# A change to a kernel

A Trainium2 kernel in raw Bass. Each change is traced through the code before it is run; then its result is given, and at the end why.

## The inputs

From the reference program:

~~~python
kernel_name = 'mk_macaron_d2_jaxref_r8_38a9f0'
~~~

The reference program's inputs, by name, type and shape:

~~~text
L0_attn_x: float32 [4, 512, 128]
L0_attn_w_attn: float32 [256, 128]
L0_attn_b_attn: float32 [256]
L0_attn_w_k2: float32 [128, 128]
L0_attn_b_k2: float32 [128]
L0_attn_w_proj: float32 [128, 128]
L0_attn_b_proj: float32 [128]
L0_ffn_W1: float32 [512, 128]
L0_ffn_b1: float32 [512]
L0_ffn_W2: float32 [128, 512]
L0_ffn_b2: float32 [128]
L1_attn_W_attn: float32 [128, 384]
L1_attn_b_attn: float32 [384]
L1_attn_W_proj: float32 [128, 128]
L1_attn_b_proj: float32 [128]
L1_ffn_Wr: float32 [128, 8]
L1_ffn_W1: float32 [8, 128, 512]
L1_ffn_W2: float32 [8, 512, 128]
~~~

## The kernel

This version passes the check below. Parts that the changes do not touch are left out, as marked.

~~~python
from contextlib import ExitStack
import numpy as np
import concourse.bass as bass
from concourse import mybir
F32 = mybir.dt.float32
F32R = mybir.dt.float32r
BF16 = mybir.dt.bfloat16
I32 = mybir.dt.int32
ALU = mybir.AluOpType
ACT = mybir.ActivationFunctionType
AX = mybir.AxisListType
P = 128
D = 128
B, T = 4, 512
NT = T // P
H, HD = 16, 8
HL = 4
NS = H // HL
VW = 32
FF = 512
NF = FF // P
E, CAP = 8, B * T // 8
LG = 256
FE = 512
NG = CAP // P
NTOK = B * T
LN_EPS = 1e-5
DEN_EPS = 1e-6
SCALE = 1.0 / np.sqrt(HD)
MA_SCALE = SCALE * 0.02
NPAIR = NT * (NT + 1) // 2
# ... lines 32 to 34 left out
def constants():
    p = np.arange(P)[:, None]
    f = np.arange(P)[None, :]
    parts = {
# ... lines 39 to 47 left out
        "down": np.broadcast_to(np.tile(np.arange(E, 0, -1.0), NT), (P, NT * E)),
        "slot_base": np.broadcast_to(np.tile(CAP * np.arange(E), NT), (P, NT * E)),
# ... lines 50 to 58 left out
var_eps rstd normed xt_mm xt_ready ffn_h ffn_act ffn_out ffn_base ffn_x x_in
qkv_mm proj_evac split_hi split_lo q_kept k_kept q_stacked k_stacked ma_q ma_k1 ma_k2 ma_k ma_hi ma_lo
mq_kept mk_kept mq_stacked mk_stacked ka_t_mm ka_tok v_aug smax_mm smax_red max_red max_t max_t_evac
max_rows st_mm exp_done pv_mm y_evac y_t rcp y_norm v_next err err_pad ma_mm ma_masked kv_mm kv_evac
ym_mm yar_mm yar_evac y_sum proj_mm attn_base attn_x x_kept
# ... lines 64 to 70 stand in the diff
          l1_w, l1_bv, l1_wp, l1_bp, wr, mw1, mw2, consts, out):
    ctx = ExitStack()
    with ctx:
        def sb(name, shape, dt=F32):
            return ctx.enter_context(nc.sbuf_tensor("sb_" + name, shape, dt))
# ... lines 76 to 80 left out
        pair = [psum(f"pair{i}", [P, 2, 512]) for i in range(2)]
        accum = [psum(f"accum{i}", [P, 512]) for i in range(2)]
        turn = [psum(f"turn{i}", [P, 512]) for i in range(2)]
# ... lines 84 to 88 left out
        def const(name):
            a, b = CONST_COLS[name]
            return cst[:, a:b]
        ident = const("ident")
# ... lines 93 to 103 left out
        l1w = sb("l1w", [P, 3 * D])
        l1wp = sb("l1wp", [P, D])
        wr_sb = sb("wr", [P, E])
        cols = sb("cols", [P, NF + 6])
        rows = sb("rows", [P, 4, D])
        x0 = sb("x0", [P, NT, D])
        x1 = sb("x1", [P, NT, D])
        x_base = sb("x_base", [P, NT, D])
        xa = sb("xa", [P, NT, D])
        xb = sb("xb", [P, NT, D])
        xn = [sb(f"xn{i}", [P, NT, D]) for i in range(3)]
        xnT = sb("xnT", [P, T])
        h_act = sb("h_act", [P, NF, T])
# ... lines 117 to 120 left out
        qf = sb("qf", [P, T])
        kf = sb("kf", [P, T])
        tmp = sb("tmp", [P, T])
        yT = sb("yT", [P, T])
        qs = sb("qs", [P, 2, T], F32R)
        ks = sb("ks", [P, 2, T], F32R)
        qaf = sb("qaf", [P, T])
        kaf = sb("kaf", [P, T])
        ka_tok = sb("ka_tok", [P, NT, D])
        with nc.sbuf_tensor("sb_k_pad", [P, H, T], F32R) as k_pad:
# ... lines 131 to 136 left out
        v_aug = sb("v_aug", [P, NT, H, VW])
        e_pad = sb("e_pad", [P, NT, H, VW])
        v_next = sb("v_next", [P, NT, D])
        err = v_next
        work = sb("work", [P, 4, 2, 512])
        y_ar = sb("y_ar", [P, NT, D])
        y_tmp = [sb(f"y_tmp{i}", [P, T]) for i in range(2)]
        kv = sb("kv", [P, NT - 1, D])
        kv1 = v_next[:].rearrange("p t d -> p (t d)")
# ... lines 146 to 148 left out
        rcp = sb("rcp", [P, NT * H])
        r8 = [sb(f"r8_{i}", [P, NT, E]) for i in range(6)]
        r1 = [sb(f"r1_{i}", [P, NT]) for i in range(9)]
        onehot_bf = sb("onehot_bf", [P, NT, E], BF16)
        carry = sb("carry", [P, E])
        spare = sb("spare", [P, NT])
# ... lines 155 to 160 stand in the diff
        yg = spent[:, 2:NT, NG * D:2 * NG * D].rearrange("p n (g d) -> p n g d", d=D)
        def dram(name, shape):
            return nc.dram_tensor(name, shape, F32, kind="Internal").ap()
        q_scr = dram("q_scr", [H, 4, HD, T])
# ... lines 165 to 176 left out
        def stk_rows(buf, hl, n):
            return buf[VW * hl:VW * hl + n].bitcast(F32)
        def bc(ap, n):
            return ap.unsqueeze(1).broadcast_to([P, n, ap.shape[1]])
# ... lines 181 to 187 stand in the diff
        block = ctx.enter_context(nc.Block())
        @block.sync
        def _(sp):
# ... lines 191 to 210 left out
            for hl in range(HL):
                r = VW * hl + 3 * HD
                dst = k_pad[r:r + 1].rearrange("r (s h) t -> r s h t", s=NS)[:, :, hl, :].bitcast(F32)
# ... lines 214 to 261 left out
                sp.dma_start(tile_rows(x_scr, b), xb[:]).then_inc(s["x_kept"], 16)
# ... lines 263 to 273 left out
            def experts(m):
                sp.wait_ge(s["scattered"], 16 * NT * B * (m + 1))
                for e in range(E):
# ... lines 277 to 279 left out
                    src = xe_scr[e * CAP:(e + 1) * CAP].rearrange("(g p) d -> p g d", p=P)
                    sp.dma_start(xg[:, n % 4], src).then_inc(xg_loaded[n % 4], 16)
# ... lines 282 to 284 left out
                answer(m, E - 1)
            def answer(m, e):
                n = E * m + e
                sp.wait_ge(s["ye_evac"], n + 1)
# ... lines 289 to 309 stand in the diff
                sp.wait_ge(s["x_kept"], 32 * B + 16)
                sp.dma_start(xa[:], tile_rows(x_scr, b)).then_inc(s["x_back"], 16)
                hold(sp, s["mixed"], NT * (B + b) + NT)
                sp.dma_start(tile_rows(out, b), xb[:]).then_inc(s["out_done"], 16)
# ... lines 314 to 317 left out
            sp.wait_ge(s["scattered"], 16 * NT * B * 2)
        @block.gpsimd
        def _(pool):
# ... lines 321 to 336 left out
            def rsqrt(r):
                hold(pool, s["moments"], NT * r + NT)
                pool.tensor_scalar(ve[:], mv[:, :, 1], LN_EPS, None, ALU.add).then_inc(s["var_eps"], 1)
                pool.wait_ge(s["var_eps"], r + 1)
                pool.tensor_tensor(rstd[:], ve[:], const("minus_half"), ALU.pow).then_inc(s["rstd"], 1)
            def add_bias(r, x, row, done):
                pool.wait_ge(s["normed"], NT * r + NT)
                pool.tensor_tensor(x[:], x[:], bc(rows[:, row, :], NT), ALU.add).then_inc(done, 1)
            def low(n, full, parts, sem, value):
                pool.wait_ge(sem, value)
                pool.tensor_tensor(parts[:, 1, :], full[:], parts[:, 0, :].bitcast(F32), ALU.subtract).then_inc(n, 1)
            def scatter(r):
                hold(pool, s["rank_j"], r + 1)
                pool.wait_ge(s["pad_zero"], 80)
                for t in range(NT):
                    pool.indirect_dma_start(xe_scr, bass.IndirectOffsetOnAxis(ap=slot[:, t:t + 1], axis=0),
                                            xn[2][:, t, :], None).then_inc(s["scattered"], 16)
            def gather(r, ready):
                for kept in ye_kept:
                    pool.wait_ge(kept, ready)
# ... lines 357 to 368 stand in the diff
                pool.tensor_copy(v_aug[:].rearrange("p t h v -> p (t h) v")[:, :, 0:HD],
                                 xn[1][:].rearrange("p t (h d) -> p (t h) d", d=HD)).then_inc(s["v_aug"], 1)
            def features(b):
# ... lines 372 to 386 stand in the diff
                rsqrt(2 * f)
                add_bias(2 * f, xa, 0, s["ffn_base"])
                if ahead:
# ... lines 390 to 418 stand in the diff
        def _(act):
            def xt(r):
                act.wait_ge(s["xt_mm"], r + 1)
                act.copy(xnT[:], turn[1][:]).then_inc(s["xt_ready"], 1)
            def gelu(f, fb, banks):
                act.wait_ge(s["ffn_h"], NF * f + fb + 1)
                act.activation(h_act[:, fb, :], banks[fb % len(banks)][:], ACT.Gelu,
                               bias=cols[:, fb:fb + 1]).then_inc(s["ffn_act"], 1)
            def router_exp(r):
                act.wait_ge(s["lg_sub"], r + 1)
                act.activation(r8[1][:], r8[0][:], ACT.Exp).then_inc(s["lg_exp"], 1)
            act.wait_ge(s["bias_prep"], 4)
            def front(step, b):
# ... lines 432 to 448 left out
            def features(b):
                act.wait_ge(s["ma_q"], b + 1)
                act.wait_ge(s["q_kept"], 48 * b + 48)
                act.copy(qs[:, 0, :], qaf[:]).then_inc(s["ma_hi"], 1)
                act.wait_ge(s["ma_k"], b + 1)
                act.wait_ge(s["k_kept"], 48 * b + 48)
                act.copy(ks[:, 0, :], kaf[:]).then_inc(s["ma_hi"], 1)
                act.wait_ge(s["ka_t_mm"], b + 1)
                act.copy(ka_tok[:].rearrange("p t d -> p (t d)"), turn[0][:]).then_inc(s["ka_tok"], 1)
# ... lines 458 to 491 left out
            act.wait_ge(s["scattered"], 16 * NT * B)
            def relu_experts(m):
                for e in range(E):
                    n = E * m + e
                    act.wait_ge(s["xg_t"], n + 1)
                    act.copy(y_tmp[n % 2][:, 0:CAP], turn[n % 2][:, 0:CAP]).then_inc(s["xg_evac"], 1)
# ... lines 498 to 525 stand in the diff
            dve.sem_inc(s["x_kept"], 16)
            dve.sem_inc(s["out_done"], 16)
            dve.wait_ge(s["loaded"], 16 * LOADS)
            w2_flat = w2[:].rearrange("p f d -> p (f d)")
            for i, w in enumerate((w1[:], w2_flat)):
                dve.tensor_reduce(wst[:, i:i + 1], w, AX.X, ALU.add, apply_absolute_value=True).then_inc(s["w_abs"], 1)
            dve.wait_ge(s["w_sum"], 1)
            dve.tensor_scalar(wst[:, 2:4], turn[0][:, 0:2], 1.0 / (FF * D), 1e-8, ALU.mult, ALU.max).then_inc(s["w_scale"], 1)
            dve.wait_ge(s["w_scale"], 1)
            dve.tensor_scalar(wst[:, 4:6], wst[:, 2:4], 0.5, None, ALU.mult).then_inc(s["w_half"], 1)
            dve.tensor_scalar(wst[:, 6:8], wst[:, 2:4], -0.5, None, ALU.mult).then_inc(s["w_half"], 1)
# ... lines 537 to 546 left out
            def moments(r, x):
                for t in range(NT):
                    dve.bn_stats(stats[:, t, :], x[:, t, :]).then_inc(s["stats"], 1)
                hold(dve, s["stats"], NT * r + NT)
                for t in range(NT):
                    dve.bn_aggr(mv[:, t, :], stats[:, t, :]).then_inc(s["moments"], 1)
            def normalise(r, x, dst):
                dve.wait_ge(s["rstd"], r + 1)
                for t in range(NT):
                    dve.tensor_scalar(dst[:, t, :], x[:, t, :], mv[:, t, 0:1], rstd[:, t:t + 1],
                                      ALU.subtract, ALU.mult).then_inc(s["normed"], 1)
            def norm(r, x, dst):
                moments(r, x)
                normalise(r, x, dst)
            def flat(a):
                return a[:].rearrange("p t d -> p (t d)")
# ... lines 563 to 568 left out
            def route(r, b):
# ... lines 570 to 612 left out
                dve.tensor_copy(slot_all[:, bass.ds(b * NT, NT)], slot[:]).then_inc(s["rank_i"], 1)
                dve.tensor_scalar(spare[:], spare[:], float(T), None, ALU.add).then_inc(s["rank_b"], 1)
# ... lines 615 to 619 left out
            def front_mid(b):
                f = ffn_of_front(b)
                ffn_x(f, x0, x1)
                moments(2 * f + 1, x1)
# ... lines 624 to 632 stand in the diff
                dve.reciprocal(kaf[:], tmp[:]).then_inc(s["ma_k"], 1)
            def maxima(b, first, last):
                for n in range(first, last):
                    hs, i = n // (NPAIR // 2), 2 * (n % (NPAIR // 2))
# ... lines 637 to 660 left out
            def batch(b, ahead):
# ... lines 662 to 669 left out
                if ahead:
                    dve.wait_ge(s["v_next"], 32 * b + 32)
                    normalise(2 * ffn_of_front(b + 1) + 1, x1, xn[1])
                answers_out(b, 2)
                if ahead:
                    split_hi(b + 1, 0)
                answers_divide(b, 2)
                if ahead:
# ... lines 678 to 683 stand in the diff
                        dve.wait_ge(s["ym_mm"], NT * b + (n - 4) // 2 + 1)
                    dve.tensor_tensor(work[:, n % 4].rearrange("p a (h q) -> p (a h) q", h=HL),
                                      pair[n % 2][:].rearrange("p a (h q) -> p (a h) q", h=HL),
                                      bc(const("key_before"), 2 * HL), ALU.mult).then_inc(s["ma_masked"], 1)
                    if n % 2 == 1 and n // 2 < NT - 1:
                        dve.wait_ge(s["kv_mm"], (NT - 1) * b + n // 2 + 1)
                        dve.tensor_tensor(kv[:, n // 2, :], turn[0][:, 0:D], const("same_head"), ALU.mult).then_inc(s["kv_evac"], 1)
                dve.wait_ge(s["ym_mm"], NT * b + NT)
                dve.wait_ge(s["yar_evac"], b + 1)
                dve.scalar_tensor_tensor(out=yT[:], in0=accum[0][:], scalar=SCALE, in1=y_tmp[0][:],
                                         op0=ALU.mult, op1=ALU.add).then_inc(s["y_sum"], 1)
                if ahead:
                    maxima(b + 1, 0, 1)
                f = ffn_of_tail(b)
                dve.wait_ge(s["proj_mm"], b + 1)
                dve.wait_ge(s["attn_base"], b + 1)
                dve.tensor_tensor(flat(xa), accum[1][:], flat(x_base), ALU.add).then_inc(s["attn_x"], 1)
# ... lines 701 to 707 stand in the diff
                dve.wait_ge(s["x_kept"], 16 * b + 16)
                ffn_x(f, xa, xb)
                moments(2 * f + 1, xb)
                if ahead:
                    maxima(b + 1, 12, 13)
                else:
                    dve.wait_ge(s["scattered"], 16 * NT * b)
# ... lines 715 to 718 left out
                route(b, b)
            front_in(0)
            front_mid(0)
# ... lines 722 to 728 stand in the diff
                batch(b, True)
            batch(B - 1, False)
            def relu_experts(m):
                for e in range(E):
                    n = E * m + e
                    dve.wait_ge(s["h_mm"], n + 1)
                    dve.tensor_scalar(work[:, n % 2, 1, :], pair[n % 2][:, 1, :], 0.0, None, ALU.max).then_inc(s["h_relu_v"], 1)
                    dve.wait_ge(s["ye_mm"], n + 1)
# ... lines 737 to 800 stand in the diff
                return pe.matmul(dst, lhsT, rhs, start=start, stop=stop, skip_group_check=True)
            def tile(a, t):
                return a[:, t * P:(t + 1) * P]
            def turn_tiles(dst, src):
# ... lines 805 to 807 left out
            def xt(r, x):
                pe.wait_ge(s["normed"], NT * r + NT)
                turn_tiles(turn[1], x).then_inc(s["xt_mm"], 1)
# ... lines 811 to 824 left out
            def route(r, ln):
                pe.wait_ge(s["xt_ready"], ln + 1)
                for t in range(NT):
                    last = mm(accum[0][:, LG + t * E:LG + (t + 1) * E], tile(xnT, t), wr_sb[:])
                last.then_inc(s["lg_mm"], 1)
                pe.wait_ge(s["top_onehot"], r + 1)
                for t in range(NT):
                    dst = accum[0][:, t * E:(t + 1) * E]
                    mm(dst, before_bf[:], onehot_bf[:, t, :], stop=t == 0)
                    for before in range(t):
                        mm(dst, ones_bf[:], onehot_bf[:, before, :], start=False, stop=before == t - 1)
                for t in range(NT):
                    last = mm(accum[0][:, NT * E:NT * E + E], ones_bf[:], onehot_bf[:, t, :], start=t == 0, stop=t == NT - 1)
                last.then_inc(s["rank_mm"], 1)
                pe.wait_ge(s["rank_c"], 2 * r + 2)
# ... lines 840 to 843 left out
            def front(step, b):
# ... lines 845 to 851 left out
                elif step == 7:
                    pe.wait_ge(s["xt_ready"], 2 * f + 2)
                    mm(accum[1][:], tile(wqk, 0), xnT[:]).then_inc(s["qkv_mm"], 1)
                elif step == 8:
                    mm(turn[1][:], tile(wqk, 1), xnT[:]).then_inc(s["qkv_mm"], 1)
# ... lines 857 to 863 stand in the diff
                last.then_inc(s["ka_t_mm"], 1)
            pairs = [(qt, kt) for qt in range(NT) for kt in range(qt + 1)]
            def max_scores(b, first, last_n):
# ... lines 867 to 869 left out
                for n in range(first, last_n):
                    hs, i = n // (NPAIR // 2), 2 * (n % (NPAIR // 2))
                    if n >= 2:
                        pe.wait_ge(s["smax_red"], NS * NPAIR // 2 * b + n - 1)
                    for a in range(2):
                        qt, kt = pairs[i + a]
                        dst = pair[n % 2][:, a, :]
# ... lines 877 to 886 left out
            def batch(b, ahead):
                def scores(n):
                    hs, kt = n // NT, n % NT
                    w = T - P * kt
                    for pr in range(2):
                        u = 2 * n + pr
                        if u >= 2:
                            pe.wait_ge(s["exp_done"], 2 * NS * NT * b + u - 1)
                        for a in range(2):
                            dst = pair[u % 2][:, a, :]
                            mm(dst[:, 0:w], tile(k_pad[:, HL * hs + 2 * pr + a, :], kt), q_stk[:, hs, kt * P:T], stop=False)
                            last = mm(dst[:, 0:P], ident_bf[:], add_k_bf[:], start=False)
                        last.then_inc(s["st_mm"], 1)
                def answers(n):
                    hs, kt = n // NT, n % NT
                    w = T - P * kt
                    pe.wait_ge(s["exp_done"], 2 * NS * NT * b + 2 * n + 2)
                    if kt == 0 and hs >= 1:
                        pe.wait_ge(s["y_evac"], NS * b + hs)
                    for hl in range(HL):
                        last = mm(accum[0][VW * hl:VW * hl + VW, kt * P:T], v_aug[:, kt, HL * hs + hl, :],
                                  work[:, 2 * (n % 2) + hl // 2, hl % 2, 0:w], start=kt == 0, stop=kt == NT - 1)
                    last.then_inc(s["pv_mm"], 1)
# ... lines 910 to 928 left out
                def ma_scores(t):
                    for pr in range(2):
# ... lines 931 to 933 left out
                        for a in range(2):
                            hs = 2 * pr + a
# ... lines 936 to 938 left out
                def ma_answers(t):
                    dst = tile(accum[0], t)
# ... lines 941 to 944 left out
                    for hl in range(HL):
                        for hs in range(NS):
                            last = mm(accum[0][VW * hs:VW * hs + VW, t * P:(t + 1) * P], e_pad[:, t, HL * hs + hl, :],
                                      tile(work[:, (2 * t + hs // 2) % 4, hs % 2, :], hl),
                                      start=t == 0 and hl == 0, stop=hl == HL - 1)
                    last.then_inc(s["ym_mm"], 1)
                pe.wait_ge(s["mq_stacked"], 64 * b + 64)
# ... lines 952 to 959 stand in the diff
                        if t:
                            pe.wait_ge(s["kv_evac"], (NT - 1) * b + t)
                        mm(turn[0][:, 0:D], ka_tok[:, t, :], err[:, t, :], start=t == 0, stop=True).then_inc(s["kv_mm"], 1)
# ... lines 963 to 966 left out
                turn_tiles(turn[1], y_ar).then_inc(s["yar_mm"], 1)
# ... lines 968 to 970 left out
                for t in range(NT):
                    last = mm(tile(accum[1], t), tile(yT, t), wp[:])
# ... lines 973 to 979 stand in the diff
                    pe.wait_ge(s["ka_tok"], b + 2)
                for i in range(NF + 1):
                    ffn_step(f, i, TAIL_BANKS)
                    if ahead:
                        max_scores(b + 1, 4 + 2 * i, 6 + 2 * i)
                xt(2 * f + 1, xn[2])
                if ahead:
                    max_scores(b + 1, 14, NS * NPAIR // 2)
                    max_turn(b + 1)
# ... lines 989 to 995 stand in the diff
            max_turn(0)
            with pe.Fori(0, B - 1) as b:
                batch(b, True)
            batch(B - 1, False)
            def experts(m):
# ... lines 1001 to 1027 left out
                for e in range(E):
                    if e + 1 < E:
                        up(e + 1)
# ... lines 1031 to 1054 stand in the diff
                            pe.wait_ge(s["l1_masked"], 2 * NT * b + n - 1)
                        for a in range(2):
                            hs = 2 * pr + a
# ... lines 1058 to 1064 stand in the diff
                        pe.wait_ge(s["l1_yev"], NT * b + t)
                    for hs in range(NS):
                        if t:
                            mm(tile(accum[0], hs), tile(kv1, hs), tile(qaf, t), stop=False)
                        for hl in range(HL):
# ... lines 1070 to 1096 stand in the diff
    import concourse.bacc as _bacc
    from concourse import mybir as _mybir
# ... lines 1099 to 1123 left out
~~~

## The check

Each version is built for the chip and then run in the instruction-level simulator with its race detector on. The run must end, and the outputs must be finite and agree with the reference within bounds. A version can fail by a data race, a semaphore race, a deadlock, NaN or inf, wrong values, a read of memory that it has not written, or a refusal by the build. The simulator fills memory that was never written with NaN and refuses most reads of bytes that still belong to an earlier tile.

## Change 1, to the kernel above

~~~diff
--- before.py
+++ after.py
@@ -64,7 +64,7 @@
 lg_mm lg_max lg_sub lg_exp top_eq top_cand top_max top_onehot top_sum top_p rank_mm rank_a rank_b rank_c
 rank_d rank_e rank_f rank_g rank_h rank_i rank_j scattered
 xg0 xg1 xg2 xg3 xg_t xg_evac h_mm h_relu_a h_relu_v ye_mm ye_evac ye_kept0 ye_kept1
-gate_in idx_in gathered x_back mixed l1_mm l1_relu l1_min l1_exp l1_feat l1_hi l1_lo l1_v
+gate_in idx_in gathered x_back mixed l1_mm l1_z l1_min l1_exp l1_feat l1_hi l1_lo l1_v l1_vaug l1_qaf
 l1_kt l1_ktok l1_qkept l1_kkept l1_qstk l1_kstk l1_s l1_masked l1_kv l1_kvev l1_y l1_yev l1_yt l1_den l1_rcp l1_yn
 l1_y1t l1_y1ev l1_out l1_base l1_x out_done consts_bf bias_prep""".split()
 def build(nc, x_in, bias_cols, w_attn_t, w_k2_t, w_proj_t, b_proj, w1_t, w2_t, b2,
@@ -155,6 +155,8 @@
         slot = sb("slot", [P, NT], I32)
         slot_all = sb("slot_all", [P, NTOK // P], I32)
         gate_all = sb("gate_all", [P, NTOK // P])
+        slot_in = sb("slot_in", [P, NT], I32)
+        q_feat, v_new = h_act[:, 0, :], h_act[:, 1, :]
         spent = e_pad[:].rearrange("p t h v -> p t (h v)")
         xg = spent[:, :, 0:NG * D].rearrange("p n (g d) -> p n g d", d=D)
         ye = spent[:, 0:2, NG * D:2 * NG * D].rearrange("p n (g d) -> p n g d", d=D)
@@ -181,7 +183,11 @@
         def ffn_of_front(b):
             return 0 if isinstance(b, int) and b == 0 else 2 * b - 1
         def ffn_of_tail(b):
-            return 2 * B - 1 if isinstance(b, int) else 2 * b + 2
+            return 2 * B - 1 if isinstance(b, int) and b == B - 1 else 2 * b + 2
+        def norm_of_entry(b):
+            return 4 * B + ffn_of_front(b)
+        def norm_of_exit(b):
+            return 4 * B + ffn_of_tail(b)
         def hold(eng, sem, value):
             eng.wait_ge(sem, value)
             eng.sem_inc(s["held"], 1)
@@ -289,21 +295,32 @@
                 dst = ye_scr[e * CAP:(e + 1) * CAP].rearrange("(g p) d -> p g d", p=P)
                 sp.dma_start(dst, ye[:, n % 2]).then_inc(ye_kept[n % 2], 16)
             experts(0)
-            with sp.Fori(0, B) as b:
-                sp.wait_ge(s["x_kept"], 16 * B + 16)
+            def x_in_again(b):
                 sp.dma_start(xa[:], tile_rows(x_scr, b)).then_inc(s["x_back"], 16)
-                sp.wait_ge(s["l1_lo"], 2 * b + 1)
+            def stack_l1(b):
+                hold(sp, s["l1_lo"], 2 * b + 1)
                 stack(qs, mq_scr, s["l1_qkept"], (0, 1, 0))
-                sp.wait_ge(s["l1_lo"], 2 * b + 2)
+                hold(sp, s["l1_lo"], 2 * b + 2)
                 stack(ks, mk_scr, s["l1_kkept"], (0, 0, 1))
-                sp.wait_ge(s["l1_qkept"], 48 * b + 48)
+                hold(sp, s["l1_qkept"], 48 * b + 48)
+                if not (isinstance(b, int) and b == 0):
+                    hold(sp, s["l1_s"], 2 * NT * b)
                 for hl in range(HL):
                     sp.dma_start(pad_rows(qa_pad, hl, 24), heads(mq_scr, hl)).then_inc(s["l1_qstk"], 16)
-                sp.wait_ge(s["l1_kkept"], 48 * b + 48)
+                hold(sp, s["l1_kkept"], 48 * b + 48)
                 for hl in range(HL):
                     sp.dma_start(stk_rows(ka_stk, hl, 24), heads(mk_scr, hl)).then_inc(s["l1_kstk"], 16)
+            def x_out_again(b):
                 hold(sp, s["l1_x"], b + 1)
                 sp.dma_start(tile_rows(x_scr, b), xb[:]).then_inc(s["x_kept"], 16)
+            sp.wait_ge(s["x_kept"], 16 * B + 16)
+            x_in_again(0)
+            stack_l1(0)
+            with sp.Fori(0, B - 1) as b:
+                x_in_again(b + 1)
+                stack_l1(b + 1)
+                x_out_again(b)
+            x_out_again(B - 1)
             experts(1)
             with sp.Fori(0, B) as b:
                 sp.wait_ge(s["mixed"], NT * (B + b))
@@ -357,12 +374,14 @@
                 hold(pool, s["idx_in"], r + 1)
                 for t in range(NT):
                     pool.indirect_dma_start(yg[:, t // 2, t % 2, :], None, ye_scr,
-                                            bass.IndirectOffsetOnAxis(ap=slot[:, t:t + 1], axis=0)).then_inc(s["gathered"], 16)
-            def front(b):
+                                            bass.IndirectOffsetOnAxis(ap=slot_in[:, t:t + 1], axis=0)).then_inc(s["gathered"], 16)
+            def front_first(b):
                 f = ffn_of_front(b)
                 rsqrt(2 * f)
                 add_bias(2 * f, x0, 0, s["ffn_base"])
-                rsqrt(2 * f + 1)
+            def front_second(b):
+                rsqrt(2 * ffn_of_front(b) + 1)
+            def front_third(b):
                 low(s["split_lo"], qf, qs, s["split_hi"], 2 * b + 1)
                 low(s["split_lo"], kf, ks, s["split_hi"], 2 * b + 2)
             def values(b):
@@ -372,15 +391,16 @@
                 low(s["split_lo"], qaf, qs, s["ma_hi"], 2 * b + 1)
                 low(s["split_lo"], kaf, ks, s["ma_hi"], 2 * b + 2)
                 pool.tensor_tensor(x_base[:], x1[:], bc(rows[:, 1, :], NT), ALU.add).then_inc(s["attn_base"], 1)
+            def errors(b, hs):
+                pool.wait_ge(s["y_norm"], NS * b + hs + 1)
+                if hs == 0:
+                    pool.wait_ge(s["v_next"], 32 * b + 32)
+                value, answer = (a[:].rearrange("p t (s h d) -> p s t h d", s=NS, h=HL)[:, hs] for a in (v_next, y_ar))
+                blocks = e_pad[:].rearrange("p t (s h) v -> p s t (h v)", s=NS)[:, hs]
+                dst = bass.AP(e_pad, blocks.offset, [blocks.ap[0], blocks.ap[1], [VW + HD, HL], [1, HD]])
+                pool.tensor_tensor(dst, value, answer, ALU.subtract).then_inc(s["err_pad"], 1)
+                pool.tensor_tensor(value, value, answer, ALU.subtract).then_inc(s["err"], 1)
             def tail(b, ahead):
-                hold(pool, s["y_norm"], NS * b + NS)
-                pool.wait_ge(s["v_next"], 32 * b + 32)
-                pool.tensor_tensor(err[:], v_next[:], y_ar[:], ALU.subtract).then_inc(s["err"], 1)
-                hold(pool, s["err"], b + 1)
-                for hl in range(HL):
-                    dst = e_pad[:].rearrange("p t (s h) v -> p h (t s) v", s=NS)[:, hl, :, HD * hl:HD * hl + HD]
-                    src = err[:].rearrange("p t (s h d) -> p h (t s) d", s=NS, h=HL)[:, hl]
-                    pool.tensor_copy(dst, src).then_inc(s["err_pad"], 1)
                 if ahead:
                     values(b + 1)
                 f = ffn_of_tail(b)
@@ -390,29 +410,50 @@
                     features(b + 1)
                 rsqrt(2 * f + 1)
                 scatter(b)
-            front(0)
+            front_first(0)
+            front_second(0)
+            front_third(0)
             pool.wait_ge(s["zeroed"], 9)
             values(0)
             features(0)
             with pool.Fori(0, B - 1) as b:
-                front(b + 1)
+                front_first(b + 1)
+                errors(b, 0)
+                errors(b, 1)
+                front_second(b + 1)
+                errors(b, 2)
+                front_third(b + 1)
+                errors(b, 3)
                 tail(b, True)
+            for hs in range(NS):
+                errors(B - 1, hs)
             tail(B - 1, False)
             pool.wait_ge(s["rank_b"], 2 * B)
             pool.memset(carry[:], 0.0).then_inc(s["zeroed"], 1)
             pool.tensor_copy(spare[:], const("spare_slot")).then_inc(s["zeroed"], 1)
-            with pool.Fori(0, B) as b:
+            def enter(b):
                 gather(b, 8 * E)
-                rsqrt(4 * B + 2 * b)
-                add_bias(4 * B + 2 * b, xb, 3, s["l1_base"])
-                pool.wait_ge(s["l1_exp"], 2 * b + 1)
-                pool.tensor_tensor(qaf[:], qf[:], tmp[:], ALU.add).then_inc(s["l1_feat"], 1)
-                pool.wait_ge(s["l1_exp"], 2 * b + 2)
-                pool.tensor_tensor(kaf[:], kf[:], y_tmp[0][:], ALU.add).then_inc(s["l1_feat"], 1)
-                low(s["l1_lo"], qaf, qs, s["l1_hi"], 2 * b + 1)
+                rsqrt(norm_of_entry(b))
+                low(s["l1_lo"], q_feat, qs, s["l1_hi"], 2 * b + 1)
                 low(s["l1_lo"], kaf, ks, s["l1_hi"], 2 * b + 2)
-                rsqrt(4 * B + 2 * b + 1)
+            def switch_values(b):
+                hold(pool, s["l1_v"], b + 1)
+                pool.tensor_copy(v_aug[:].rearrange("p t h v -> p (t h) v")[:, :, 0:HD],
+                                 v_new.rearrange("p (t h d) -> p (t h) d", t=NT, h=H)).then_inc(s["l1_vaug"], 1)
+            def switch_base(b):
+                pool.tensor_tensor(x_base[:], x1[:], bc(rows[:, 3, :], NT), ALU.add).then_inc(s["l1_base"], 1)
+            enter(0)
+            switch_values(0)
+            switch_base(0)
+            with pool.Fori(0, B - 1) as b:
+                enter(b + 1)
+                hold(pool, s["l1_y"], NT * b + NT)
+                switch_values(b + 1)
+                rsqrt(norm_of_exit(b))
+                switch_base(b + 1)
                 scatter(B + b)
+            rsqrt(norm_of_exit(B - 1))
+            scatter(2 * B - 1)
             with pool.Fori(0, B) as b:
                 gather(B + b, 16 * E)
         @block.scalar
@@ -498,28 +539,42 @@
                     act.wait_ge(s["h_mm"], n + 1)
                     act.activation(work[:, n % 2, 0, :], pair[n % 2][:, 0, :], ACT.Relu).then_inc(s["h_relu_a"], 1)
             relu_experts(0)
-            with act.Fori(0, B) as b:
-                xt(4 * B + 2 * b)
-                bq, bk = cols[:, NF + 3:NF + 4], cols[:, NF + 4:NF + 5]
-                act.wait_ge(s["l1_mm"], 3 * b + 1)
-                act.activation(qf[:], pair[0][:, 0, :], ACT.Relu, bias=bq).then_inc(s["l1_relu"], 1)
-                act.wait_ge(s["l1_mm"], 3 * b + 2)
-                act.activation(kf[:], pair[0][:, 1, :], ACT.Relu, bias=bk).then_inc(s["l1_relu"], 1)
-                act.wait_ge(s["l1_min"], 2 * b + 1)
-                act.activation(tmp[:], tmp[:], ACT.Exp).then_inc(s["l1_exp"], 1)
-                act.wait_ge(s["l1_min"], 2 * b + 2)
-                act.activation(y_tmp[0][:], y_tmp[0][:], ACT.Exp).then_inc(s["l1_exp"], 1)
-                act.wait_ge(s["l1_feat"], 2 * b + 1)
-                act.copy(qs[:, 0, :], qaf[:]).then_inc(s["l1_hi"], 1)
-                act.wait_ge(s["l1_feat"], 2 * b + 2)
-                act.copy(ks[:, 0, :], kaf[:]).then_inc(s["l1_hi"], 1)
+            def enter(step, b):
+                if step == 0:
+                    xt(norm_of_entry(b))
+                elif step <= 2:
+                    i = step - 1
+                    act.wait_ge(s["l1_mm"], 3 * b + i + 1)
+                    act.activation((qf, kf)[i][:], turn[1][:], ACT.Identity,
+                                   bias=cols[:, NF + 3 + i:NF + 4 + i]).then_inc(s["l1_z"], 1)
+                    act.wait_ge(s["l1_min"], 2 * b + i + 1)
+                    least = (tmp, y_tmp[0])[i]
+                    act.activation(least[:], least[:], ACT.Exp).then_inc(s["l1_exp"], 1)
+                else:
+                    act.wait_ge(s["l1_feat"], 2 * b + 1)
+                    act.copy(qs[:, 0, :], q_feat).then_inc(s["l1_hi"], 1)
+                    act.wait_ge(s["l1_feat"], 2 * b + 2)
+                    act.copy(ks[:, 0, :], kaf[:]).then_inc(s["l1_hi"], 1)
+            def switch(b):
+                act.copy(qaf[:], q_feat).then_inc(s["l1_qaf"], 1)
                 act.wait_ge(s["l1_kt"], b + 1)
-                act.copy(ka_tok[:].rearrange("p t d -> p (t d)"), turn[1][:]).then_inc(s["l1_ktok"], 1)
+                act.copy(ka_tok[:].rearrange("p t d -> p (t d)"), turn[0][:]).then_inc(s["l1_ktok"], 1)
+            def leave(b, ahead):
                 act.wait_ge(s["l1_y1t"], b + 1)
                 act.copy(yT[:], turn[1][:]).then_inc(s["l1_y1ev"], 1)
-                xt(4 * B + 2 * b + 1)
+                if ahead:
+                    switch(b + 1)
+                xt(norm_of_exit(b))
                 router_exp(B + b)
-                act.wait_ge(s["scattered"], 16 * NT * (B + b) + 16 * NT)
+            for step in range(4):
+                enter(step, 0)
+            switch(0)
+            with act.Fori(0, B - 1) as b:
+                for step in range(4):
+                    enter(step, b + 1)
+                leave(b, True)
+            leave(B - 1, False)
+            act.wait_ge(s["scattered"], 16 * NT * 2 * B)
             relu_experts(1)
         @block.vector
         def _(dve):
@@ -624,9 +679,10 @@
             def split_hi(b, i):
                 dve.wait_ge(s["proj_evac"], 3 * b + i + 1)
                 dve.tensor_copy((qs, ks)[i][:, 0, :], (qf, kf)[i][:]).then_inc(s["split_hi"], 1)
-            def features(b):
+            def query_features(b):
                 dve.scalar_tensor_tensor(out=qaf[:], in0=qf[:], scalar=0.02, in1=qf[:],
                                          op0=ALU.mult, op1=ALU.min).then_inc(s["ma_q"], 1)
+            def key_features(b):
                 dve.wait_ge(s["proj_evac"], 3 * b + 3)
                 dve.tensor_scalar(tmp[:], tmp[:], 1.0, None, ALU.add).then_inc(s["ma_k1"], 1)
                 dve.wait_ge(s["ma_k1"], b + 1)
@@ -678,6 +734,8 @@
                     split_hi(b + 1, 1)
                 answers_out(b, 3)
                 answers_divide(b, 3)
+                if ahead:
+                    key_features(b + 1)
                 for n in range(2 * NT):
                     dve.wait_ge(s["ma_mm"], 2 * NT * b + n + 1)
                     if n >= 4:
@@ -701,7 +759,7 @@
                 dve.wait_ge(s["attn_x"], b + 1)
                 moments(2 * f, xa)
                 if ahead:
-                    features(b + 1)
+                    query_features(b + 1)
                 normalise(2 * f, xa, xn[0])
                 if ahead:
                     maxima(b + 1, 1, 12)
@@ -722,7 +780,8 @@
             normalise(1, x1, xn[1])
             split_hi(0, 0)
             split_hi(0, 1)
-            features(0)
+            key_features(0)
+            query_features(0)
             maxima(0, 0, NS * NPAIR // 2)
             max_of_tiles(0)
             with dve.Fori(0, B - 1) as b:
@@ -737,64 +796,101 @@
                     if n >= 2:
                         dve.wait_ge(ye_kept[n % 2], 16 * (n // 2))
                     dve.tensor_copy(ye[:, n % 2].rearrange("p g d -> p (g d)"), accum[n % 2][:, 0:NG * D]).then_inc(s["ye_evac"], 1)
-            def combine(r, b, scattered):
-                dve.wait_ge(s["scattered"], 16 * NT * scattered)
-                dve.tensor_copy(slot[:], slot_all[:, bass.ds(b * NT, NT)]).then_inc(s["idx_in"], 1)
+            def combine(r, b, dst):
+                dve.tensor_copy(slot_in[:], slot_all[:, bass.ds(b * NT, NT)]).then_inc(s["idx_in"], 1)
                 dve.tensor_copy(r1[8][:], gate_all[:, bass.ds(b * NT, NT)]).then_inc(s["gate_in"], 1)
                 dve.wait_ge(s["gate_in"], r + 1)
                 dve.wait_ge(s["x_back"], 16 * r + 16)
                 dve.wait_ge(s["gathered"], 16 * NT * r + 16 * NT)
                 for t in range(NT):
-                    dve.scalar_tensor_tensor(out=xb[:, t, :], in0=yg[:, t // 2, t % 2, :], scalar=r1[8][:, t:t + 1],
+                    dve.scalar_tensor_tensor(out=dst[:, t, :], in0=yg[:, t // 2, t % 2, :], scalar=r1[8][:, t:t + 1],
                                              in1=xa[:, t, :], op0=ALU.mult, op1=ALU.add).then_inc(s["mixed"], 1)
                 dve.wait_ge(s["mixed"], NT * r + NT)
             relu_experts(0)
             dve.wait_ge(s["zeroed"], 11)
-            with dve.Fori(0, B) as b:
-                combine(b, b, b + B)
-                norm(4 * B + 2 * b, xb, xn[1])
-                for i, z in enumerate((tmp, y_tmp[0])):
-                    dve.wait_ge(s["l1_relu"], 2 * b + i + 1)
-                    dve.tensor_scalar(z[:], pair[0][:, i, :], cols[:, NF + 3 + i:NF + 4 + i], 0.0,
-                                      ALU.add, ALU.min).then_inc(s["l1_min"], 1)
+            def enter_in(b):
+                combine(b, b, x1)
+                norm(norm_of_entry(b), x1, xn[1])
+            def least(b, i):
+                dve.wait_ge(s["l1_z"], 2 * b + i + 1)
+                dve.tensor_scalar((tmp, y_tmp[0])[i][:], (qf, kf)[i][:], 0.0, None, ALU.min).then_inc(s["l1_min"], 1)
+            def feature(b, i):
+                dve.wait_ge(s["l1_exp"], 2 * b + i + 1)
+                dve.scalar_tensor_tensor(out=(q_feat, kaf[:])[i], in0=(qf, kf)[i][:], scalar=0.0, in1=(tmp, y_tmp[0])[i][:],
+                                         op0=ALU.max, op1=ALU.add).then_inc(s["l1_feat"], 1)
+            def values(b):
                 dve.wait_ge(s["l1_mm"], 3 * b + 3)
-                dve.tensor_tensor(v_aug[:, :, :, 0:HD],
-                                  pair[1][:, 0, :].rearrange("p (t h d) -> p t h d", t=NT, h=H),
-                                  rows[:, 2, :].rearrange("p (h d) -> p h d", h=H).unsqueeze(1).broadcast_to([P, NT, H, HD]),
-                                  ALU.add).then_inc(s["l1_v"], 1)
-                for t in range(NT):
-                    for pr in range(2):
-                        n = 2 * t + pr
-                        dve.wait_ge(s["l1_s"], 2 * NT * b + n + 1)
-                        if n >= 4:
-                            dve.wait_ge(s["l1_y"], NT * b + (n - 4) // 2 + 1)
-                        dve.tensor_tensor(work[:, n % 4].rearrange("p a (h q) -> p (a h) q", h=HL),
-                                          pair[n % 2][:].rearrange("p a (h q) -> p (a h) q", h=HL),
-                                          bc(const("key_upto"), 2 * HL), ALU.mult).then_inc(s["l1_masked"], 1)
+                dve.tensor_tensor(v_new.rearrange("p (t d) -> p t d", t=NT), turn[1][:].rearrange("p (t d) -> p t d", t=NT),
+                                  bc(rows[:, 2, :], NT), ALU.add).then_inc(s["l1_v"], 1)
+            def mask(b, t):
+                for pr in range(2):
+                    n = 2 * t + pr
+                    dve.wait_ge(s["l1_s"], 2 * NT * b + n + 1)
+                    if n >= 4:
+                        dve.wait_ge(s["l1_y"], NT * b + (n - 4) // 2 + 1)
+                    dve.tensor_tensor(work[:, n % 4].rearrange("p a (h q) -> p (a h) q", h=HL),
+                                      pair[n % 2][:].rearrange("p a (h q) -> p (a h) q", h=HL),
+                                      bc(const("key_upto"), 2 * HL), ALU.mult).then_inc(s["l1_masked"], 1)
+            def state(b, t):
+                dve.wait_ge(s["l1_kv"], (NT - 1) * b + t + 1)
+                if t:
                     dve.wait_ge(s["l1_y"], NT * b + t + 1)
-                    dve.tensor_copy(y_tmp[1][:], accum[0][:]).then_inc(s["l1_yev"], 1)
-                    if t < NT - 1:
-                        dve.wait_ge(s["l1_kv"], (NT - 1) * b + t + 1)
-                        dve.tensor_tensor(kv1, accum[1][:], const("same_head_v"), ALU.mult).then_inc(s["l1_kvev"], 1)
-                    dve.wait_ge(s["l1_yt"], NT * b + t + 1)
-                    y = turn[0][:].rearrange("p (h v) -> p h v", v=VW)
-                    dve.tensor_scalar(rcp[:, 0:H], y[:, :, HD], DEN_EPS, None, ALU.add).then_inc(s["l1_den"], 1)
-                    dve.wait_ge(s["l1_den"], NT * b + t + 1)
-                    dve.reciprocal(rcp[:, H:2 * H], rcp[:, 0:H]).then_inc(s["l1_rcp"], 1)
-                    dve.wait_ge(s["l1_rcp"], NT * b + t + 1)
-                    dve.tensor_tensor(y_ar[:, t, :].rearrange("p (h d) -> p h d", d=HD), y[:, :, 0:HD],
-                                      rcp[:, H:2 * H].unsqueeze(2).broadcast_to([P, H, HD]), ALU.mult).then_inc(s["l1_yn"], 1)
+                dve.tensor_tensor(kv1, accum[1][:], const("same_head_v"), ALU.mult).then_inc(s["l1_kvev"], 1)
+            def numerators(b, t):
+                dve.wait_ge(s["l1_y"], NT * b + t + 1)
+                if t:
+                    dve.wait_ge(s["l1_yt"], NT * b + t)
+                dve.tensor_copy(y_tmp[1][:], accum[0][:]).then_inc(s["l1_yev"], 1)
+            def divide(b, t):
+                dve.wait_ge(s["l1_yt"], NT * b + t + 1)
+                y = turn[0][:].rearrange("p (h v) -> p h v", v=VW)
+                dve.tensor_scalar(rcp[:, 0:H], y[:, :, HD], DEN_EPS, None, ALU.add).then_inc(s["l1_den"], 1)
+                dve.wait_ge(s["l1_den"], NT * b + t + 1)
+                dve.reciprocal(rcp[:, H:2 * H], rcp[:, 0:H]).then_inc(s["l1_rcp"], 1)
+                dve.wait_ge(s["l1_rcp"], NT * b + t + 1)
+                dve.tensor_tensor(y_ar[:, t, :].rearrange("p (h d) -> p h d", d=HD), y[:, :, 0:HD],
+                                  rcp[:, H:2 * H].unsqueeze(2).broadcast_to([P, H, HD]), ALU.mult).then_inc(s["l1_yn"], 1)
+            def attend(b, ahead):
+                mask(b, 0)
+                state(b, 0)
+                for t in range(NT):
+                    if t + 1 < NT:
+                        mask(b, t + 1)
+                    numerators(b, t)
+                    if ahead and t == 3:
+                        feature(b + 1, 0)
+                        least(b + 1, 1)
+                    if t + 1 < NT - 1:
+                        state(b, t + 1)
+                    divide(b, t)
+                    if ahead and t == 1:
+                        enter_in(b + 1)
+                    if ahead and t == 2:
+                        least(b + 1, 0)
+                if ahead:
+                    feature(b + 1, 1)
+                    values(b + 1)
                 dve.wait_ge(s["l1_out"], b + 1)
                 dve.wait_ge(s["l1_base"], b + 1)
                 dve.wait_ge(s["x_kept"], 16 * (B + b) + 16)
-                dve.tensor_tensor(flat(xb), accum[1][:], flat(xb), ALU.add).then_inc(s["l1_x"], 1)
+                dve.tensor_tensor(flat(xb), accum[1][:], flat(x_base), ALU.add).then_inc(s["l1_x"], 1)
                 dve.wait_ge(s["l1_x"], b + 1)
-                norm(4 * B + 2 * b + 1, xb, xn[2])
+                moments(norm_of_exit(b), xb)
+                hold(dve, s["scattered"], 16 * NT * (B + b))
+                normalise(norm_of_exit(b), xb, xn[2])
                 route(B + b, b)
+            enter_in(0)
+            for i in range(2):
+                least(0, i)
+                feature(0, i)
+            values(0)
+            with dve.Fori(0, B - 1) as b:
+                attend(b, True)
+            attend(B - 1, False)
             relu_experts(1)
             with dve.Fori(0, B) as b:
                 dve.wait_ge(s["out_done"], 16 * b + 16)
-                combine(B + b, b, 2 * B)
+                combine(B + b, b, xb)
         @block.tensor
         def _(pe):
             def mm(dst, lhsT, rhs, start=True, stop=True):
@@ -857,7 +953,7 @@
                 elif step == 9:
                     pe.wait_ge(s["proj_evac"], 3 * b + 1)
                     mm(accum[1][:], wk2[:], xnT[:]).then_inc(s["qkv_mm"], 1)
-            def key_features(b):
+            def turn_keys(b):
                 pe.wait_ge(s["ma_k"], b + 1)
                 for t in range(NT):
                     last = pe.transpose(tile(turn[0], t), tile(kaf, t), ident)
@@ -952,8 +1048,8 @@
                 pe.wait_ge(s["mk_stacked"], 64 * b + 64)
                 pe.wait_ge(s["ka_tok"], b + 1)
                 ma_scores(0)
-                pe.wait_ge(s["err"], b + 1)
-                pe.wait_ge(s["err_pad"], HL * b + HL)
+                pe.wait_ge(s["err"], NS * b + NS)
+                pe.wait_ge(s["err_pad"], NS * b + NS)
                 pe.wait_ge(s["y_norm"], NS * b + NS)
                 for t in range(NT):
                     if t < NT - 1:
@@ -973,7 +1069,7 @@
                 last.then_inc(s["proj_mm"], 1)
                 f = ffn_of_tail(b)
                 if ahead:
-                    key_features(b + 1)
+                    turn_keys(b + 1)
                 xt(2 * f, xn[0])
                 if ahead:
                     max_scores(b + 1, 2, 4)
@@ -989,7 +1085,7 @@
                 route(b, 2 * f + 1)
             for step in range(FRONT_STEPS):
                 front(step, 0)
-            key_features(0)
+            turn_keys(0)
             pe.wait_ge(s["pad_one"], 64)
             max_scores(0, 0, NS * NPAIR // 2)
             pe.wait_ge(s["ka_tok"], 1)
@@ -1031,24 +1127,27 @@
                     down(e)
             pe.wait_ge(s["experts_loaded"], 16 * 2 * E)
             experts(0)
-            with pe.Fori(0, B) as b:
-                xt(4 * B + 2 * b, xn[1])
-                pe.wait_ge(s["xt_ready"], 4 * B + 2 * b + 1)
-                mm(pair[0][:, 0, :], tile(l1w, 0), xnT[:]).then_inc(s["l1_mm"], 1)
-                mm(pair[0][:, 1, :], tile(l1w, 1), xnT[:]).then_inc(s["l1_mm"], 1)
-                for t in range(NT):
-                    last = mm(tile(pair[1][:, 0, :], t), tile(xnT, t), tile(l1w, 2))
-                last.then_inc(s["l1_mm"], 1)
+            def enter(step, b):
+                if step == 0:
+                    xt(norm_of_entry(b), xn[1])
+                elif step <= 2:
+                    if step == 1:
+                        pe.wait_ge(s["xt_ready"], norm_of_entry(b) + 1)
+                    else:
+                        pe.wait_ge(s["l1_z"], 2 * b + 1)
+                    mm(turn[1][:], tile(l1w, step - 1), xnT[:]).then_inc(s["l1_mm"], 1)
+                else:
+                    pe.wait_ge(s["l1_z"], 2 * b + 2)
+                    for t in range(NT):
+                        last = mm(tile(turn[1], t), tile(xnT, t), tile(l1w, 2))
+                    last.then_inc(s["l1_mm"], 1)
+            def turn_key_features(b):
                 pe.wait_ge(s["l1_feat"], 2 * b + 2)
                 for t in range(NT):
-                    last = pe.transpose(tile(turn[1], t), tile(kaf, t), ident)
+                    last = pe.transpose(tile(turn[0], t), tile(kaf, t), ident)
                 last.then_inc(s["l1_kt"], 1)
-                pe.wait_ge(s["l1_qstk"], 64 * b + 64)
-                pe.wait_ge(s["l1_kstk"], 64 * b + 64)
-                pe.wait_ge(s["l1_v"], b + 1)
-                pe.wait_ge(s["l1_min"], 2 * b + 2)
-                pe.wait_ge(s["l1_ktok"], b + 1)
-                def l1_scores(t):
+            def attend(b, ahead):
+                def scores(t):
                     for pr in range(2):
                         n = 2 * t + pr
                         if n >= 2:
@@ -1058,7 +1157,12 @@
                             last = mm(pair[n % 2][:, a, :], tile(ka_stk[:, hs, :], t),
                                       qa_pad[:, HL * hs:HL * hs + HL, t * P:(t + 1) * P])
                         last.then_inc(s["l1_s"], 1)
-                def l1_answers(t):
+                def state(t):
+                    if t:
+                        pe.wait_ge(s["l1_kvev"], (NT - 1) * b + t)
+                    mm(accum[1][:], ka_tok[:, t, :], v_aug[:, t].rearrange("p h v -> p (h v)"),
+                       start=t == 0).then_inc(s["l1_kv"], 1)
+                def answers(t):
                     pe.wait_ge(s["l1_masked"], 2 * NT * b + 2 * t + 2)
                     if t:
                         pe.wait_ge(s["l1_kvev"], (NT - 1) * b + t)
@@ -1070,27 +1174,48 @@
                             last = mm(accum[0][VW * hl:VW * hl + VW, hs * P:(hs + 1) * P], v_aug[:, t, HL * hs + hl, :],
                                       tile(work[:, (2 * t + hs // 2) % 4, hs % 2, :], hl), start=t == 0)
                     last.then_inc(s["l1_y"], 1)
-                l1_scores(0)
-                for t in range(NT):
-                    l1_answers(t)
-                    if t < NT - 1:
-                        mm(accum[1][:], ka_tok[:, t, :], v_aug[:, t].rearrange("p h v -> p (h v)"),
-                           start=t == 0).then_inc(s["l1_kv"], 1)
-                        l1_scores(t + 1)
+                pe.wait_ge(s["l1_qstk"], 64 * b + 64)
+                pe.wait_ge(s["l1_kstk"], 64 * b + 64)
+                pe.wait_ge(s["l1_vaug"], b + 1)
+                pe.wait_ge(s["l1_qaf"], b + 1)
+                pe.wait_ge(s["l1_ktok"], b + 1)
+                scores(0)
+                state(0)
+                for t in range(NT):
+                    if t + 1 < NT:
+                        scores(t + 1)
+                    answers(t)
+                    if t + 1 < NT - 1:
+                        state(t + 1)
                     pe.wait_ge(s["l1_yev"], NT * b + t + 1)
                     if t:
                         pe.wait_ge(s["l1_yn"], NT * b + t)
                     for hs in range(NS):
                         last = pe.transpose(tile(turn[0], hs), tile(y_tmp[1], hs), ident)
                     last.then_inc(s["l1_yt"], 1)
+                    if ahead and t == 2:
+                        enter(0, b + 1)
+                        enter(1, b + 1)
+                if ahead:
+                    enter(2, b + 1)
+                    enter(3, b + 1)
+                    pe.wait_ge(s["l1_v"], b + 2)
                 pe.wait_ge(s["l1_yn"], NT * b + NT)
                 turn_tiles(turn[1], y_ar).then_inc(s["l1_y1t"], 1)
                 pe.wait_ge(s["l1_y1ev"], b + 1)
                 for t in range(NT):
                     last = mm(tile(accum[1], t), tile(yT, t), l1wp[:])
                 last.then_inc(s["l1_out"], 1)
-                xt(4 * B + 2 * b + 1, xn[2])
-                route(B + b, 4 * B + 2 * b + 1)
+                if ahead:
+                    turn_key_features(b + 1)
+                xt(norm_of_exit(b), xn[2])
+                route(B + b, norm_of_exit(b))
+            for step in range(4):
+                enter(step, 0)
+            turn_key_features(0)
+            with pe.Fori(0, B - 1) as b:
+                attend(b, True)
+            attend(B - 1, False)
             experts(1)
 def kernel(**inputs):
     import numpy as _np
~~~

### Trace

1. Hunks in order.
- Names: `l1_relu` goes; `l1_z`, `l1_vaug`, `l1_qaf` come.
- `slot_in`; `q_feat`, `v_new` as views of `h_act`.
- `norm_of_entry`, `norm_of_exit`.
- SP: layer-1 loop pipelined; `xa`, `x_scr`, `qs`, `ks`, `qa_pad`, `ka_stk`.
- Pool: gather through `slot_in`; `front` split; `errors`; `enter`, `switch_values`, `switch_base`.
- ACT: `enter`, `switch`, `leave`; `turn[1]`, `turn[0]`, `qf`, `kf`, `qaf`.
- DVE: `key_features` moved earlier; `combine` into `x1`; `attend`.
- PE: `err` counts; `enter`, `attend`.

2. Norm order. Layer 0 uses 4B = 16 norms. Entry numbers are 16, 17, 19, 21; exit numbers are 18, 20, 22 and 23 for the integer B-1. Issue order on DVE, Pool, ACT and PE is entry0, entry1, exit0, entry2, exit1, entry3, exit2, exit3, which is 16 to 23 in sequence. The counts of `moments`, `rstd`, `normed`, `xt_mm` agree.

3. `errors`. `dst` has steps `[VW + HD, HL]`: head hl lands at 40·hl, which is column 8·hl of block hl, as in the removed copy. `value` and `answer` are [P, NT, HL, HD], the same shape. The second instruction writes `value`, which the first reads, with no wait. The Trainium skill, "GPSIMD Engine Reference", warns of partitions written by a different core; here each core keeps its own 16. The pair is a write after a read on one engine and stays a residual risk. `err` and `err_pad` reach NS·b+4, matching PE's waits.

4. Dropped `hold(pool, s["err"])` and earlier writes to `e_pad`. `errors(b+1, 0)` follows `scatter(b)`, which holds on `rank_j` b+1, after `ym_mm` of batch b was waited on by DVE. The reads of `e_pad` and `err` are complete by then. `values(b+1)` overwrites `v_aug` after `errors(b, 3)` waited `y_norm` 4b+4; its own first line is left out.

5. `key_features(b+1)` writes `kaf` earlier. Readers of `kaf` for batch b are `turn_keys(b)`, the ACT copy and Pool `low`. DVE waits `ma_mm` of batch b only afterwards, but `answers_divide(b, 3)` precedes, and PE ran `turn_keys(b)` long before. Pool's `features(b)` precedes `rsqrt(2f+1)` of tail b-1; `rstd` increments on a later Pool instruction, and SP's stack lines are left out.

6. Deadlock over SP, trip b=0. SP: `x_in_again(1)`, then `l1_lo` 3. That needs `l1_hi` 3, `l1_feat` 3 at DVE t=3, `l1_exp` 3, `l1_min` 3 at t=2, `l1_z` 3, PE `enter(1, 1)` at t=2, `normed` from `enter_in(1)` at DVE t=1, which needs `x_back` 32 and `gathered` 128. Both are issued beforehand. `l1_lo` 4 needs `feature(1, 1)`, PE `enter(2, 1)` after t=3. DVE at t=3: `numerators` (gives `l1_yev` 4), `feature(1,0)`, `least(1,1)` waits `l1_z` 4; PE's t=3 transposes need `l1_yev` 4 and `l1_yn` 3, both done, so `enter(2,1)` runs and ACT, past `l1_exp` 3, gives `l1_z` 4. `x_out_again(0)` then waits `l1_x` 1, which needs `x_kept` 80, already met, and `l1_base` 1. No cycle forms.

7. `xa`: does `x_in_again(b+1)` overwrite it while `combine(b)` reads? `stack_l1(b)` held on `l1_lo` 2b+2, downstream of `mixed`. Closed. `x_in_again(0)` follows `x_kept` 80. Rows b+1 of `x_scr` are read, rows b written.

8. `qs`, `ks`: ACT `copy(qs[:, 0, :], q_feat)` for b+1 against the stack DMA of b. PE waited `l1_qstk` 64b+64, issued after `l1_qkept` 48b+48; ACT waits `l1_feat` 2b+3, downstream of PE. Closed, likewise `ks` by `l1_kstk`. `qa_pad`, `ka_stk` are rewritten after `l1_s` 8(b+1), all scores of b.

9. `q_feat`: `switch(b+1)` copies it to `qaf` after `l1_y1t` b+1, so all `answers` reading `qaf` are finished; ACT earlier waited `l1_feat`. The next write, `feature(b+2, 0)`, follows `l1_s` waits, and PE waited `l1_qaf` b+2. `qaf` for b=0 is written by `switch(0)` before `l1_qaf` 1. `v_new`: `values(b+2)` follows PE's `l1_vaug` b+2. `switch_values(b+1)` holds on `l1_y` 4b+4; matmuls complete in order, so `state(2)` is done as well. `h_act` was last used by layer-0 FFN.

10. `x_base`: `switch_base(b+1)` follows `rsqrt(norm_of_exit(b))`, which holds on `moments`, after `l1_x` b+1. It reads `x1` of b+1, ordered by `rsqrt(entry)`. The next write of `x1`, `enter_in(b+2)`: is it after `switch_base(b+1)`? `combine` waits `gathered`, from gather DMAs that Pool issues after `switch_base(b+1)` and `scatter`, behind `hold` on `idx_in`. Issue is not completion; no wait on `l1_base` precedes it. For `switch_base(0)`, the gather of `enter(1)` waits `idx_in` 2, issued at DVE t=1 of `attend(0)`, far later. The order is by queue only; this is the weakest place, and the Trainium skill does not say how the detector treats it.

11. `l1_base` semantic: `x_base` = `x1` + row 3, the same sum as the former `add_bias`.

12. `turn[1]`: xt matmul (entry), ACT copy, `xt_ready`, q matmul, `l1_z` 2b+3, k matmul, `l1_z` 2b+4, v matmul, `l1_v` b+2, `turn_tiles`, `l1_y1ev`, `xt(exit)`. ACT is sole PSUM reader for q and k now. Entry xt of b+2 follows `route`'s `xt_ready` wait. For the last batch `l1_v` 4 was waited in trip 2; for b=0, `l1_vaug` 1 implies `l1_v` 1.

13. `turn[0]`: `turn_key_features(b+1)` follows `l1_yn` 4b+4; the t=0 transposes follow `l1_ktok`.

14. `accum[1]`, `kv1`: `state(t+1)` on PE waits `l1_kvev` t+1; DVE `state(t)` waits `l1_y` t+1, so `answers(t)` has read the former `kv1`, and `answers(t+1)` waits `l1_kvev` t+1. At t=0, `kv1` was last read by `answers(3)` of b-1. `state(0)` of b+1 follows `normed(exit b)`, after `l1_x`. No cycle: `mask(t+1)` waits `l1_y` at most t.

15. `y_tmp[1]`: guarded by the new `l1_yt` wait. `pair[0]` in `scores(1)` waits `l1_masked` 1, given by `mask(0)`. `work` slots 2, 3 at t=1 are free.

16. `slot_in`: rewritten after `gathered` of the previous round. `slot` and `xn[2]`: `hold` on `scattered` 64(B+b) precedes `normalise` and `route`. `yg` is regathered after `idx_in` r+1, issued after `mixed` was waited. `experts(1)` on SP waits `scattered` 512. The value 64(B+b) is not overrun, since `scatter(B+b)` needs `rank_j` from the later `route`.

17. Features: max(z,0)+exp(min(z,0)) with z carrying the bias, the same as before. `qf` for b+1 is overwritten after `l1_mm`, downstream of earlier `feature`. Added space is 16 bytes.

18. No certain fault appears. Possible ones, ranked: the read of `x1` in `switch_base` against `combine`, separated only by Pool's queue and `dve.wait_ge(s["gathered"], ...)`; then the unwaited pair in `errors`. The first would show as a data race. The riskiest access is the first, closed if at all by the `gathered` wait; the forecast leans to a pass.

Verdict before the run: it passes the check (chance of passing: 57 in 100).

### Result

The version failed with a data race.

~~~text
RaceCondition: Single-core race (core 0)
WRITE(sb_x1) without proper synchronization with prior op READ(sb_x1) which is Pool instruction #142, but this WRITE is only synchronized with Pool instructions through #141.
Prior Instruction I-678 :  PL TensorTensor out=[dt.float32@sb_x_base_set:[[512, 128], [1, 512]]] in=[dt.float32@sb_x1_set:[[512, 128], [1, 512]], dt.float32@sb_rows_set+384:[[512, 128], [0, 4], [1, 128]]] op=AluOpType.add  update:S[s_l1_base]++1
Current Instruction I-2203 : DVE TensorScalarPtr wait:S[s_gathered]>=R[DVE_tmp_2200] out=[dt.float32@sb_x1_set:[[512, 128], [1, 128]]] in=[dt.float32@sb_e_pad_set+1280:[[2048, 128], [1, 128]], dt.float32@sb_r1_8_set:[[4, 128], [1, 1]], dt.float32@sb_xa_set:[[512, 128], [1, 128]]] op0=AluOpType.mult reverse0=False op1=AluOpType.add reverse1=False apply_transpose=False is_tensor_scalar_addr=False is_scalar_tensor_tensor=True is_tensor_tensor_scan=False negate_second_output=False  update:S[s_mixed]++1
~~~

## Trying a fix

Step 10 found it: I-678 is `switch_base` reading `x1`, I-2203 the DVE write in `combine`, and the `gathered` wait covers Pool only through #141, not #142. A repair must put a wait on `l1_base` before `enter_in(b + 1)`.

~~~diff
--- before.py
+++ after.py
@@ -865,4 +865,5 @@
                     divide(b, t)
                     if ahead and t == 1:
+                        dve.wait_ge(s["l1_base"], b + 1)
                         enter_in(b + 1)
                     if ahead and t == 2:
~~~

`switch_base(b)` raises `l1_base` to b+1 when its read of `x1` is complete, so `combine` cannot overwrite a row early. It precedes `enter(b + 1)` on Pool, so no cycle forms. The next increment follows `moments` of the entry norm, hence the new wait. No space is added. The remaining risk is a second race in the pipelined layer-1 loop, in its later trips or in left-out lines; a pass is likelier. Chance of passing: 82 in 100.

The patched version passed the check.

The run confirms that the wait on `l1_base` closes the reported race and that no further one shows; the patched version was not run on a chip. The patch cures the fault and the pipelining stays; `combine` already waits for gathers that Pool issues behind the same read. Two sentences before the patch say too much. The message gives #141 as the limit for the write under all its waits, not as what the `gathered` wait covers. The repair also need not stand before `enter_in(b + 1)`: a wait on `l1_base` on Pool, between `switch_base` and the gathers that `combine` waits for, would order the pair too (not run). The printed code shows no other place that needs this wait.

## Why change 1 failed

The rule comes from the message: a wait on DMAs issued behind a Pool read, with no wait or drain for the read before they are issued, does not cover that read. The Trainium skill, "GPSIMD Engine Reference", says of Pool instructions that each Q7 core moves on alone. Before the change, `add_bias` worked on `xb`, and DVE waited for `l1_base` before the next `combine`.

On a chip two tiles of attention and a gather lie between the accesses (not run).

The trace in hindsight. Step 10 found the pair: "Issue is not completion; no wait on `l1_base` precedes it" and "The order is by queue only". Between the two it offered timing ("far later"). Step 18 went wrong: "closed if at all by the `gathered` wait; the forecast leans to a pass". It assumed that completed gather DMAs might imply completion of an earlier Pool compute instruction.

The printed code settled it. The read increments only `l1_base`; in the failing version DVE's wait for b+1 stands after the `t` loop that holds `enter_in(b + 1)`; the first later Pool compute instruction, in the `rsqrt` of the entry norm, follows the write. The check fails a pair of conflicting accesses by two engines that nothing orders, whatever the margin, so step 10 already implied a failure.

Step 6 omits that `l1_hi` 3 follows ACT's `enter(2, 1)` and so also needs `l1_mm` 5 and `l1_min` 4; no cycle results. Its "Both are issued beforehand" is false for the gather: Pool's `gather(1, ...)` holds on `idx_in` 2, which `combine` itself raises just before it waits for `gathered` 128; this makes no cycle either. Step 4's "its own first line is left out" is false too: the body of `values` on Pool is printed, a single `pool.tensor_copy` without a wait.

To carry over. When a loop is pipelined so that the next trip's write moves ahead of an existing wait, check that the write is still ordered after the completion of the previous trip's read: by a wait on the reader's own increment, by a chain of waits that starts there, or by another increment that cannot come before the read is complete. A wait on DMAs issued later from the reader's Pool queue, with no wait or drain for the read before they are issued, does not close the pair, nor does a long gap in time.
